# A change to a kernel

A Trainium2 kernel in Tile for eight cores. Each change is traced through the code before it is run; then its result is given, and at the end why.

## The inputs

From the reference program:

~~~python
kernel_name = 'mk_seq_preln_d1_jaxref_r4_aba6a8'
~~~

The reference program's inputs, by name, type and shape, before any split over the cores:

~~~text
L0_attn_x: bfloat16 [8, 1024, 256]
L0_attn_gamma: bfloat16 [256]
L0_attn_Wq: bfloat16 [256, 1024]
L0_attn_Wkv: bfloat16 [256, 2048]
L0_attn_W_bilinear: bfloat16 [16, 64, 64]
L0_attn_Wo: bfloat16 [1024, 256]
L0_ffn_ln1_g: bfloat16 [256]
L0_ffn_ln1_b: bfloat16 [256]
L0_ffn_w1: bfloat16 [1024, 256]
L0_ffn_b1: bfloat16 [1024]
L0_ffn_ln2_g: bfloat16 [1024]
L0_ffn_ln2_b: bfloat16 [1024]
L0_ffn_w2: bfloat16 [256, 1024]
L0_ffn_b2: bfloat16 [256]
~~~

## The kernel

This version passes the check below.

~~~python
import numpy as np
import concourse.bass as bass
import concourse.tile as tile
from concourse import mybir
FP32 = mybir.dt.float32
FP16 = mybir.dt.float16
BF16 = mybir.dt.bfloat16
ACT = mybir.ActivationFunctionType
ALU = mybir.AluOpType
AX = mybir.AxisListType
N = 1024
DIM = 256
NT = 8
NP = 8
EPS = 1e-5
def input_shard_spec():
    return {"L0_attn_x": (("core_a", "core_b", "hbm"), None, None)}
def _tables():
    d = 64
    theta = (1.0 / np.float32(10000.0) ** (np.arange(0, d, 2, dtype=np.float32) / np.float32(d))).astype(np.float32)
    fr = np.arange(N, dtype=np.float32)[:, None] * theta[None, :]
    emb = np.concatenate([fr, fr], axis=-1).astype(np.float32)
    c, s = np.cos(emb).T, np.sin(emb).T
    idx = np.arange(64)
    sgn = np.where(idx % 2 == 0, -1.0, 1.0)[:, None]
    cos2 = np.concatenate([c, c], 0)
    sin_signed = np.concatenate([s * sgn] * 2, 0)
    sin_partner = np.concatenate([s[idx ^ 1] * -sgn] * 2, 0)
    perm = (np.arange(128)[None, :] * 8 + np.arange(8)[:, None]).reshape(-1)
    tab = np.stack([cos2, sin_signed, sin_partner], 1)[:, :, perm].astype(np.float16)
    return tab
def kernel(tc, ins, outs):
    nc = tc.nc
    I = {k[3:]: v[tuple(slice(None) for _ in v.shape)] for k, v in ins.items()}
    out = outs[0]
    tab_np = _tables()
    tab_d = nc.inline_tensor(tab_np, name="rope_tab")
    eye_d = nc.inline_tensor(np.eye(128, dtype=np.float16), name="eye16")
    from contextlib import ExitStack
    with ExitStack() as st:
        cp = st.enter_context(tc.sbuf_pool(name="const", bufs=1))
        wp = st.enter_context(tc.sbuf_pool(name="work", bufs=2))
        dp = st.enter_context(tc.tile_pool(name="dram", bufs=1, space=bass.MemoryType.DRAM))
        psS = st.enter_context(tc.psum_pool(name="psS", bufs=3))
        psM = st.enter_context(tc.psum_pool(name="psM", bufs=2))
        held = [0]
        used = [0]
        def mtile(shape, dt=FP32):
            return psM.tile(shape, dt, name="m", tag="m")
        ET = mybir.EngineType
        st.enter_context(tc.manual_schedule(engines={ET.PE, ET.DVE, ET.Activation, ET.Pool, ET.SP}))
        x_sb = cp.tile([128, NT, DIM], BF16, name="x_sb")
        xv = I["attn_x"][0].rearrange("(p t) d -> p t d", p=128)
        wq = cp.tile([128, 2, 1024], BF16, name="wq")
        wkv = cp.tile([128, 2, 2048], BF16, name="wkv")
        wkv_v = I["attn_Wkv"].rearrange("(c p) n -> p c n", p=128)
        ident = cp.tile([128, 128], FP16, name="ident")
        vecs = cp.tile([128, 6, 2], BF16, name="vecs")
        tab = cp.tile([128, 3, 1024], FP16, name="tab")
        bd = cp.tile([128, NP, 128], BF16, name="bd")
        bdp = cp.tile([128, NP, 128], BF16, name="bdp")
        wo = cp.tile([128, 8, DIM], BF16, name="wo")
        hv = cp.tile([128, 3, 8], BF16, name="hv")
        b2bc = cp.tile([128, DIM], BF16, name="b2bc")
        wt = wp.tile([128, 2, 8, DIM], BF16, name="g", tag="g", bufs=1)
        wz = wp.tile([128, 2, 8, DIM], BF16, name="gq", tag="gq", bufs=1)
        w1t = wt[:, 0].rearrange("p a b -> p (a b)")
        w2t = wt[:, 1].rearrange("p a b -> p (a b)")
        neg = wz[:, 0].rearrange("p a b -> p (a b)")
        nc.sync.dma_start(out=x_sb[:, 0:4], in_=xv[:, 0:4])
        nc.scalar.dma_start(out=x_sb[:, 4:8], in_=xv[:, 4:8])
        nc.gpsimd.dma_start(out=ident[:], in_=eye_d[:, :])
        nc.vector.memset(bd[:], 0.0)
        nc.vector.memset(bdp[:], 0.0)
        nc.gpsimd.dma_start(out=vecs[:, 0, :], in_=I["attn_gamma"].rearrange("(c p) -> p c", p=128), allow_slow_non_contiguous=True)
        nc.sync.dma_start(out=wkv[:, :, 0:1024], in_=wkv_v[:, :, 0:1024])
        nc.scalar.dma_start(out=wq[:], in_=I["attn_Wq"].rearrange("(c p) n -> p c n", p=128))
        nc.sync.dma_start(out=tab[:], in_=tab_d[:, :, :])
        W = I["attn_W_bilinear"]
        for par in range(2):
            o = 64 * par
            wv_ = W[par::2].rearrange("q d e -> d q e")
            (nc.sync if par else nc.scalar).dma_start(out=bd[o:o + 64, :, o:o + 64], in_=wv_)
            (nc.sync if par else nc.scalar).dma_start(out=bdp[o:o + 64:2, :, o:o + 64], in_=wv_[1::2])
            (nc.sync if par else nc.scalar).dma_start(out=bdp[o + 1:o + 64:2, :, o:o + 64], in_=wv_[0::2])
        def late_loads():
            nc.sync.dma_start_transpose(out=w1t.rearrange("p (a b) -> p a b", a=2), in_=I["ffn_w1"])
            nc.sync.dma_start_transpose(out=wt[:, 1], in_=I["ffn_w2"])
        def late_loads2():
            nc.gpsimd.dma_start(out=wkv[:, :, 1024:2048], in_=wkv_v[:, :, 1024:2048])
            nc.gpsimd.dma_start(out=hv[:, 1, :], in_=I["ffn_ln2_g"].rearrange("(c p) -> p c", p=128), allow_slow_non_contiguous=True)
            nc.gpsimd.dma_start(out=hv[:, 2, :], in_=I["ffn_ln2_b"].rearrange("(c p) -> p c", p=128), allow_slow_non_contiguous=True)
            nc.gpsimd.dma_start(out=vecs[:, 1, :], in_=I["ffn_ln1_g"].rearrange("(c p) -> p c", p=128), allow_slow_non_contiguous=True)
            nc.gpsimd.dma_start(out=vecs[:, 2, :], in_=I["ffn_ln1_b"].rearrange("(c p) -> p c", p=128), allow_slow_non_contiguous=True)
            nc.gpsimd.dma_start(out=hv[:, 0, :], in_=I["ffn_b1"].rearrange("(c p) -> p c", p=128), allow_slow_non_contiguous=True)
            nc.gpsimd.dma_start(out=b2bc[:], in_=I["ffn_b2"].partition_broadcast(128))
            nc.gpsimd.dma_start(out=wo[:], in_=I["attn_Wo"].rearrange("(c p) n -> p c n", p=128))
        st6 = cp.tile([128, NT, 6], FP32, name="st6")
        mv = cp.tile([128, NT, 2], FP32, name="mv")
        rr = cp.tile([128, NT], FP32, name="rr")
        xnT = cp.tile([128, 2, N], FP16, name="xnT")
        xh = cp.tile([128, NT, DIM], FP16, name="xh")
        gam = cp.tile([128, 2], FP32, name="gam")
        mhalf = cp.tile([128, NT], FP32, name="mhalf")
        nc.gpsimd.memset(mhalf[:], -0.5)
        nc.gpsimd.tensor_copy(out=gam[:], in_=vecs[:, 0, :])
        def double_rstd(r, var, n):
            nc.gpsimd.tensor_scalar(out=r, in0=var, scalar1=1.0 + EPS, scalar2=EPS * EPS, op0=ALU.mult, op1=ALU.add)
            nc.gpsimd.tensor_tensor(out=r, in0=r, in1=mhalf[:, 0:n], op=ALU.pow)
        for h in range(2):
            for t in range(4 * h, 4 * h + 4):
                nc.vector.bn_stats(out=st6[:, t, :], in_=x_sb[:, t, :])
                nc.vector.bn_aggr(out=mv[:, t, :], in_=st6[:, t, :])
            double_rstd(rr[:, 4 * h:4 * h + 4], mv[:, 4 * h:4 * h + 4, 1], 4)
        for h in range(2):
            for t in range(4 * h, 4 * h + 4):
                nc.vector.tensor_scalar(out=xh[:, t, :], in0=x_sb[:, t, :], scalar1=mv[:, t, 0:1],
                                        scalar2=rr[:, t:t + 1], op0=ALU.subtract, op1=ALU.mult)
            for c in range(2):
                pt = mtile([128, 512], FP16)
                for i in range(4):
                    t = 4 * h + i
                    nc.tensor.transpose(out=pt[:, i * 128:(i + 1) * 128], in_=xh[:, t, c * 128:(c + 1) * 128], identity=ident[:])
                if c == 0:
                    nc.vector.tensor_scalar(out=xnT[:, c, h * 512:(h + 1) * 512], in0=pt[:], scalar1=gam[:, c:c + 1], scalar2=None, op0=ALU.mult)
                else:
                    nc.scalar.activation(out=xnT[:, c, h * 512:(h + 1) * 512], in_=pt[:], func=ACT.Copy, scale=gam[:, c:c + 1])
        kt = cp.tile([128, NP, N], FP16, name="kt")
        va = cp.tile([128, NT, 16, 65], FP16, name="va")
        qz = [cp.tile([128, 2, 512], FP16, name=f"qz{p}") for p in range(NP)]
        def qz_zero(p, e):
            e.memset(qz[p][64:128, 0, :], 0.0)
            e.memset(qz[p][0:64, 1, :], 0.0)
        def g_k(p):
            kraw = wp.tile([128, N], FP16, name="kraw")
            for j in range(2):
                while held[0] or used[0]:
                    yield
                ps = mtile([128, 512])
                used[0] = 1
                for c in range(2):
                    nc.tensor.matmul(ps[:], wkv[:, c, p * 128:(p + 1) * 128], xnT[:, c, j * 512:(j + 1) * 512], start=c == 0, stop=c == 1)
                nc.scalar.copy(out=kraw[:, j * 512:(j + 1) * 512], in_=ps[:])
                yield
            kc = wp.tile([128, N], FP16, name="kc")
            ks = wp.tile([128, N], FP16, name="ks")
            for j in range(2):
                s = slice(j * 512, (j + 1) * 512)
                e = nc.vector if p == 0 else nc.gpsimd
                e.tensor_tensor(out=kc[:, s], in0=kraw[:, s], in1=tab[:, 0, s], op=ALU.mult)
                e.tensor_tensor(out=ks[:, s], in0=kraw[:, s], in1=tab[:, 2, s], op=ALU.mult)
            yield
            yield
            yield
            for j in range(2):
                while held[0] or used[0]:
                    yield
                ps = mtile([128, 512])
                used[0] = 1
                nc.tensor.matmul(ps[:], bd[:, p, :], kc[:, j * 512:(j + 1) * 512], start=True, stop=False)
                nc.tensor.matmul(ps[:], bdp[:, p, :], ks[:, j * 512:(j + 1) * 512], start=False, stop=True)
                nc.scalar.mul(out=kt[:, p, j * 512:(j + 1) * 512], in_=ps[:], mul=0.125)
                yield
        def g_v(p):
            for tb in range(2):
                while held[0] or used[0]:
                    yield
                ps = mtile([128, 4, 128])
                used[0] = 1
                for i in range(4):
                    t = tb * 4 + i
                    for c in range(2):
                        nc.tensor.matmul(ps[:, i, :], xnT[:, c, t * 128:(t + 1) * 128],
                                         wkv[:, c, 1024 + p * 128:1024 + (p + 1) * 128], start=c == 0, stop=c == 1)
                nc.scalar.copy(out=va[:, tb * 4:(tb + 1) * 4, 2 * p:2 * p + 2, 0:64],
                               in_=ps[:].rearrange("p i (h d) -> p i h d", h=2))
                yield
        def g_q(p, half):
            o = half * 512
            while held[0] or used[0]:
                yield
            ps = mtile([128, 512])
            used[0] = 1
            for c in range(2):
                nc.tensor.matmul(ps[:], wq[:, c, p * 128:(p + 1) * 128], xnT[:, c, o:o + 512], start=c == 0, stop=c == 1)
            qraw = wp.tile([128, 512], FP16, name="qraw")
            nc.scalar.copy(out=qraw[:], in_=ps[:])
            yield
            qsw = wp.tile([128, 512], FP16, name="qsw")
            nc.sync.dma_start(out=qsw[0:128:2, :], in_=qraw[1:128:2, :])
            nc.sync.dma_start(out=qsw[1:128:2, :], in_=qraw[0:128:2, :])
            qa = wp.tile([128, 512], FP16, name="qa")
            eq = nc.vector if (p, half) == (0, 0) else nc.gpsimd
            eq.tensor_tensor(out=qa[:], in0=qraw[:], in1=tab[:, 0, o:o + 512], op=ALU.mult)
            yield
            yield
            qb = wp.tile([128, 512], FP16, name="qb")
            eq.tensor_tensor(out=qb[:], in0=qsw[:], in1=tab[:, 1, o:o + 512], op=ALU.mult)
            if half == 0 and p > 0:
                qz_zero(p, nc.gpsimd)
            yield
            yield
            yield
            yield
            for par in range(2):
                s = slice(64 * par, 64 * par + 64)
                nc.vector.tensor_tensor(out=qz[p][s, par, :], in0=qa[s, :], in1=qb[s, :], op=ALU.add)
            yield
        w1q = cp.tile([128, 2, 1024], BF16, name="w1q")
        gp = cp.tile([128, 8, 256], FP16, name="gp")
        b1f = cp.tile([128, 8], FP32, name="b1f")
        g1s = cp.tile([128, 2, 2], FP32, name="g1s")
        dbc = cp.tile([128, DIM], FP32, name="dbc")
        sc = cp.tile([128, 8], FP32, name="sc")
        ones_bf = cp.tile([128, 1], BF16, name="ones_bf")
        ones16c = cp.tile([128, 1], FP16, name="ones16c")
        onesf = cp.tile([128, 128], FP32, name="onesf")
        ones16 = cp.tile([128, 128], FP16, name="ones16")
        ab = cp.tile([128, 2], FP32, name="ab")
        mn = cp.tile([128, 2], FP32, name="mn")
        g2f = cp.tile([128, 8, 1], FP32, name="g2f")
        def g_prep():
            nc.gpsimd.memset(ones_bf[:], 1.0 / 1024)
            nc.gpsimd.memset(ones16c[:], 1.0 / 1024)
            nc.gpsimd.memset(onesf[:], 1.0)
            nc.gpsimd.memset(ones16[:], 1.0 / 1024)
            nc.gpsimd.tensor_copy(out=b1f[:], in_=hv[:, 0, :])
            nc.gpsimd.tensor_copy(out=g2f[:, :, 0], in_=hv[:, 1, :])
            bb = wp.tile([128, 8, 128], BF16, name="bb", tag="aT")
            nc.gpsimd.tensor_copy(out=bb[:], in_=hv[:, 2, :].unsqueeze(2).to_broadcast([128, 8, 128]))
            while held[0] or used[0]:
                yield
            pm = mtile([128, 2])
            used[0] = 1
            held[0] = 1
            nc.tensor.matmul(pm[:], onesf[:], ab[:], start=True, stop=True)
            yield
            nc.vector.tensor_scalar(out=mn[:], in0=pm[:], scalar1=1.0 / (1024 * 256), scalar2=EPS, op0=ALU.mult, op1=ALU.max)
            held[0] = 0
            nc.vector.reciprocal(out=sc[:, 0:2], in_=mn[:])
            nc.vector.reciprocal(out=sc[:, 2:4], in_=sc[:, 0:2])
            yield
            nc.gpsimd.tensor_scalar(out=sc[:, 4:5], in0=sc[:, 1:2], scalar1=sc[:, 1:2], scalar2=-1.0, op0=ALU.mult, op1=ALU.mult)
            nc.gpsimd.tensor_scalar(out=sc[:, 5:6], in0=sc[:, 4:5], scalar1=-EPS, scalar2=None, op0=ALU.mult)
            nc.gpsimd.tensor_scalar(out=g1s[:, 0, :], in0=vecs[:, 1, :], scalar1=sc[:, 2:3], scalar2=None, op0=ALU.mult)
            nc.gpsimd.tensor_scalar(out=g1s[:, 1, :], in0=vecs[:, 2, :], scalar1=sc[:, 2:3], scalar2=None, op0=ALU.mult)
            for src, dst, k in ((w2t, wz[:, 1].rearrange("p a b -> p (a b)"), 1),
                                (w1t, w1q[:].rearrange("p a b -> p (a b)"), 0)):
                nc.vector.tensor_scalar(out=neg, in0=src, scalar1=sc[:, k:k + 1], scalar2=-0.5, op0=ALU.mult, op1=ALU.is_lt)
                yield
                nc.vector.tensor_scalar(out=dst, in0=src, scalar1=sc[:, k:k + 1], scalar2=0.5, op0=ALU.mult, op1=ALU.is_gt)
                yield
                nc.vector.tensor_tensor(out=dst, in0=dst, in1=neg, op=ALU.subtract)
                yield
            w2q = wz[:, 1]
            g2 = xh
            for c in range(8):
                nc.vector.tensor_scalar(out=g2[:, c, :], in0=w2q[:, c, :], scalar1=g2f[:, c, :], scalar2=None, op0=ALU.mult)
                if c % 4 == 3:
                    yield
            yield
            while held[0] or used[0]:
                yield
            pc = mtile([128, DIM])
            used[0] = 1
            held[0] = 1
            for c in range(8):
                nc.tensor.matmul(pc[:], ones16[:], g2[:, c, :], start=c == 0, stop=c == 7)
            yield
            csum = wp.tile([128, DIM], FP16, name="csum", tag="qraw")
            nc.vector.tensor_copy(out=csum[:], in_=pc[:])
            held[0] = 0
            yield
            for c in range(8):
                nc.vector.tensor_tensor(out=gp[:, c, 0:DIM], in0=g2[:, c, :], in1=csum[:], op=ALU.subtract)
                if c % 2 == 1:
                    yield
            while held[0] or used[0]:
                yield
            pd = mtile([128, DIM])
            used[0] = 1
            held[0] = 1
            for c in range(8):
                nc.tensor.matmul(pd[:], bb[:, c, :], w2q[:, c, :], start=c == 0, stop=c == 7)
            yield
            nc.vector.scalar_tensor_tensor(out=dbc[:], in0=pd[:], scalar=sc[:, 3:4], in1=b2bc[:], op0=ALU.mult, op1=ALU.add)
            held[0] = 0
            yield
        SENDS = ((0, 4), (4, 6), (6, 7), (7, 8))
        every = [dp.tile([8, 128, t1 - t0, DIM], BF16, name=f"every{t0}") for t0, t1 in SENDS]
        obuf = cp.tile([128, NT, DIM], BF16, name="obuf")
        x1d = {}
        posted = set()
        out_ready = set()
        normed = set()
        def g_post(t, attn, hslot, hTt):
            aT = wp.tile([128, 8, 128], FP16, name="aT", tag="aT")
            nc.sync.dma_start_transpose(out=aT[:], in_=attn[:])
            yield
            yield
            yield
            yield
            while held[0] or used[0]:
                yield
            py = mtile([128, DIM])
            held[0] = 1
            used[0] = 1
            for c in range(8):
                nc.tensor.matmul(py[:], aT[:, c, :], wo[:, c, :], start=c == 0, stop=c == 7)
            yield
            x1 = wp.tile([128, DIM], FP32, name="x1")
            nc.vector.tensor_tensor(out=x1[:], in0=py[:], in1=x_sb[:, t, :], op=ALU.add)
            held[0] = 0
            s6 = wp.tile([128, 6], FP32, name="s6")
            m2 = wp.tile([128, 2], FP32, name="m2")
            r2 = wp.tile([128, 1], FP32, name="r2")
            nc.vector.bn_stats(out=s6[:], in_=x1[:])
            nc.vector.bn_aggr(out=m2[:], in_=s6[:])
            double_rstd(r2[:], m2[:, 1:2], 1)
            yield
            xd = wp.tile([128, DIM], FP32, name="xd", bufs=5)
            nc.gpsimd.tensor_tensor(out=xd[:], in0=x1[:], in1=dbc[:], op=ALU.add)
            x1d[t] = xd
            yield
            xh1 = wp.tile([128, DIM], FP16, name="xh1")
            nc.vector.tensor_scalar(out=xh1[:], in0=x1[:], scalar1=m2[:, 0:1], scalar2=r2[:], op0=ALU.subtract, op1=ALU.mult)
            yield
            while held[0] or used[0]:
                yield
            pt = mtile([128, 2, 128], FP16)
            used[0] = 1
            for c in range(2):
                nc.tensor.transpose(out=pt[:, c, :], in_=xh1[:, c * 128:(c + 1) * 128], identity=ident[:])
            for c in range(2):
                o = hTt[:, c, hslot * 128:(hslot + 1) * 128]
                nc.scalar.activation(out=o, in_=pt[:, c, :], func=ACT.Identity,
                                     scale=g1s[:, 0, c:c + 1], bias=g1s[:, 1, c:c + 1])
            posted.add(t)
            yield
        def g_ffn(tiles, hTt):
            n = 128 * len(tiles)
            while not posted.issuperset(tiles):
                yield
            g = wp.tile([128, 8, 512], FP16, name="g", tag="g", bufs=1)
            gq = wp.tile([128, 8, 512], BF16, name="gq", tag="gq", bufs=1)
            while held[0] or used[0]:
                yield
            for hc in range(8):
                ph = mtile([128, 512])
                used[0] = 1
                for c in range(2):
                    nc.tensor.matmul(ph[:, 0:n], w1q[:, c, hc * 128:(hc + 1) * 128], hTt[:, c, 0:n], start=c == 0, stop=c == 1)
                nc.scalar.activation(out=g[:, hc, 0:n], in_=ph[:, 0:n], func=ACT.Gelu, bias=b1f[:, hc:hc + 1])
                nc.gpsimd.tensor_tensor(out=gq[:, hc, 0:n], in0=g[:, hc, 0:n], in1=g[:, hc, 0:n], op=ALU.mult)
            yield
            yield
            for i, t in enumerate(tiles):
                s = slice(i * 128, (i + 1) * 128)
                while held[0] or used[0]:
                    yield
                pq = mtile([128, 2])
                held[0] = 1
                used[0] = 1
                for hc in range(8):
                    nc.tensor.matmul(pq[:, 0:1], g[:, hc, s], ones16c[:], start=hc == 0, stop=hc == 7)
                for hc in range(8):
                    nc.tensor.matmul(pq[:, 1:2], gq[:, hc, s], ones_bf[:], start=hc == 0, stop=hc == 7)
                yield
                q = wp.tile([128, 4], FP32, name="q4")
                nc.vector.tensor_copy(out=q[:, 0:2], in_=pq[:])
                held[0] = 0
                nc.vector.scalar_tensor_tensor(out=q[:, 2:3], in0=q[:, 0:1], scalar=q[:, 0:1], in1=q[:, 1:2], op0=ALU.mult, op1=ALU.subtract)
                nc.vector.tensor_scalar(out=q[:, 1:2], in0=q[:, 2:3], scalar1=sc[:, 4:5], scalar2=sc[:, 5:6], op0=ALU.mult, op1=ALU.add)
                nc.gpsimd.tensor_tensor(out=q[:, 3:4], in0=q[:, 1:2], in1=mhalf[:, 0:1], op=ALU.pow)
                while held[0] or used[0]:
                    yield
                po = mtile([128, 256])
                held[0] = 1
                used[0] = 1
                for hc in range(8):
                    nc.tensor.matmul(po[:], g[:, hc, s], gp[:, hc, :], start=hc == 0, stop=hc == 7)
                yield
                nc.vector.scalar_tensor_tensor(out=obuf[:, t, :], in0=po[:], scalar=q[:, 3:4], in1=x1d[t][:], op0=ALU.mult, op1=ALU.add)
                held[0] = 0
                out_ready.add(t)
                yield
        attn = {t: cp.tile([128, 1024], FP16, name=f"attn{t}") for t in range(6)}
        attn[6], attn[7] = attn[0], attn[1]
        hA = cp.tile([128, 2, 512], FP16, name="hA")
        hB = cp.tile([128, 2, 512], FP16, name="hB")
        units = [(p, t) for p in range(NP) for t in range(4)] + [(p, t) for t in range(4, 8) for p in range(NP)]
        LAG = 5
        starts = {}
        def at(slot, gen):
            starts.setdefault(slot, []).append(gen)
        gk = {p: g_k(p) for p in range(NP)}
        gq_ = {(p, h): g_q(p, h) for p in range(NP) for h in range(2)}
        gv = {p: g_v(p) for p in range(NP)}
        for p in range(NP):
            b = 8 * p
            at(max(b - 16, 0), gk[p])
            at(max(b - 14, 0), gq_[p, 0])
            at(max(b - 4, 0), gv[p])
            at(b + 12 if p < 7 else 57, gq_[p, 1])
        at(10, g_prep())
        for i in range(4):
            at(2 * (28 + i + LAG) + 3, g_post(i, attn[i], i, hA))
        at(86, g_ffn([0, 1, 2, 3], hA))
        for i in range(4, 6):
            at(2 * (8 * i + 7 + LAG) + 3, g_post(i, attn[i], i - 4, hB))
        Pt, Ss, Os = {}, {}, {}
        def finish(g):
            if g in active:
                active.remove(g)
            used[0] = 0
            for _ in g:
                used[0] = 0
        def qk(s):
            p, t = units[s // 2]
            if s % 2 == 0:
                finish(gk[p])
                finish(gq_[p, t // 4])
            par, tl = s % 2, t % 4
            S = psS.tile([128, N], FP32, name="S", tag="S")
            Ss[s] = S
            for j in range(2):
                nc.tensor.matmul(S[:, j * 512:(j + 1) * 512], qz[p][:, par, tl * 128:(tl + 1) * 128],
                                 kt[:, p, j * 512:(j + 1) * 512], start=True, stop=True)
        def soft(s):
            u, par = s // 2, s % 2
            if par == 0:
                Pt[u] = wp.tile([128, 2, N], FP16, name="P", tag="P", bufs=3)
            P, S = Pt[u], Ss.pop(s)
            nm = wp.tile([128, 1], FP32, name="nm", bufs=6)
            nc.vector.tensor_reduce(out=nm[:], in_=S[:], axis=AX.X, op=ALU.max, negate=True)
            nc.scalar.activation(out=P[:, par, :], in_=S[:], func=ACT.Exp, bias=nm[:, 0:1])
            if par == 1:
                PT = wp.tile([128, 16, 128], FP16, name="PT", tag="PT", bufs=6)
                nc.sync.dma_start_transpose(out=PT[:], in_=P[:].rearrange("p a n -> p (a n)"))
                Pt[u] = PT
        def pv(s, wide=False):
            u, par = s // 2, s % 2
            p, t = units[u]
            if par == 0:
                if wide:
                    Os[u] = psS.tile([128, N], FP32, name="S", tag="S")[:, 0:130].rearrange("p (h d) -> p h d", h=2)
                else:
                    Os[u] = mtile([128, 2, 65])
            PT, O = Pt[u], Os[u]
            for c in range(8):
                nc.tensor.matmul(O[:, par, :], PT[:, par * 8 + c, :], va[:, c, 2 * p + par, :], start=c == 0, stop=c == 7)
            if par == 1:
                Pt.pop(u)
        def norm(u):
            p, t = units[u]
            O = Os.pop(u)
            rc = wp.tile([128, 2, 1], FP32, name="rc", bufs=4)
            nc.vector.reciprocal(out=rc[:], in_=O[:, :, 64:65])
            nc.vector.tensor_tensor(out=attn[t][:, p * 128:(p + 1) * 128].rearrange("p (h d) -> p h d", h=2),
                                    in0=O[:, :, 0:64], in1=rc[:].to_broadcast([128, 2, 64]), op=ALU.mult)
            normed.add((p, t))
        active = []
        k0, q0 = gk[0], gq_[0, 0]
        def step(g):
            used[0] = 0
            next(g)
        step(q0)
        step(k0)
        step(k0)
        qz_zero(0, nc.vector)
        step(k0)
        step(q0)
        late_loads()
        late_loads2()
        step(k0)
        step(k0)
        step(k0)
        step(k0)
        junk = wz[:, 1].rearrange("p a b -> p (a b)")
        step(q0)
        step(q0)
        for k in range(2):
            nc.scalar.activation(out=junk, in_=wt[:, k].rearrange("p a b -> p (a b)"), func=ACT.Abs, accum_out=ab[:, k:k + 1])
        finish(q0)
        finish(k0)
        nc.gpsimd.memset(va[:, :, :, 64:65], 1.0)
        qk(0)
        qk(1)
        for g in (gk[1], gq_[1, 0]):
            active.append(g)
        def slot(s):
            used[0] = 0
            if s >= 2 * LAG + 2 and s % 2 == 0 and s // 2 - LAG - 1 < 64:
                norm(s // 2 - LAG - 1)
            active.extend(g for g in starts.pop(s, []) if g not in active)
            for g in list(active):
                try:
                    next(g)
                except StopIteration:
                    active.remove(g)
            if 0 <= s - 2 * LAG < 128:
                pv(s - 2 * LAG)
            if s + 2 < 128:
                qk(s + 2)
            if s < 128:
                soft(s)
        ov = out.rearrange("b (p t) d -> b p t d", p=128)
        is0 = nc.sync.partition_id() == 0
        groups = [list(range(8))]
        def send(cc, sem, k):
            t0, t1 = SENDS[k]
            e = every[k]
            inc = cc.remote_dma_broadcast_einops(e[:].rearrange("r p t d -> r p (t d)"), obuf[:, t0:t1, :].rearrange("p t d -> p (t d)"),
                                                 remote_sem=sem, repeat="R p f -> S R p f")
            cc.wait_inc(sem, inc, acquire=[e[:]])
        def store(k, r=slice(0, 8)):
            t0, t1 = SENDS[k]
            nc.sync.dma_start(out=ov[r, :, t0:t1, :], in_=every[k][r], cond=is0)
        def g_storeA():
            for r in range(8):
                store(0, slice(r, r + 1))
                yield
        ffn45 = g_ffn([4, 5], hB)
        for s in range(128):
            if s >= 112 and ffn45 is not None and posted.issuperset((4, 5)):
                with tc.collective(replica_groups=groups, shared_outs=[every[0][:]], sems=1) as cc:
                    send(cc, cc.sems[0], 0)
                active.append(ffn45)
                ffn45 = None
                at(s + 4, g_storeA())
            slot(s)
        assert ffn45 is None and not starts
        for g in list(active):
            finish(g)
        def post_ln(t, py):
            x1 = wp.tile([128, DIM], FP32, name="x1")
            nc.vector.tensor_tensor(out=x1[:], in0=py[:], in1=x_sb[:, t, :], op=ALU.add)
            s6 = wp.tile([128, 6], FP32, name="s6")
            m2 = wp.tile([128, 2], FP32, name="m2")
            r2 = wp.tile([128, 1], FP32, name="r2")
            nc.vector.bn_stats(out=s6[:], in_=x1[:])
            nc.vector.bn_aggr(out=m2[:], in_=s6[:])
            double_rstd(r2[:], m2[:, 1:2], 1)
            return x1, m2, r2
        def post_xh(t, x1, m2, r2):
            xh1 = wp.tile([128, DIM], FP16, name="xh1")
            nc.vector.tensor_scalar(out=xh1[:], in0=x1[:], scalar1=m2[:, 0:1], scalar2=r2[:], op0=ALU.subtract, op1=ALU.mult)
            pt = mtile([128, 2, 128], FP16)
            for c in range(2):
                nc.tensor.transpose(out=pt[:, c, :], in_=xh1[:, c * 128:(c + 1) * 128], identity=ident[:])
            o = hB[:, :, (t - 4) * 128:(t - 3) * 128]
            nc.vector.tensor_scalar(out=o[:, 0], in0=pt[:, 0, :], scalar1=g1s[:, 0, 0:1], scalar2=g1s[:, 1, 0:1], op0=ALU.mult, op1=ALU.add)
            nc.scalar.activation(out=o[:, 1], in_=pt[:, 1, :], func=ACT.Identity, scale=g1s[:, 0, 1:2], bias=g1s[:, 1, 1:2])
        def post_xd(t, x1):
            xd = wp.tile([128, DIM], FP32, name="xd", bufs=5)
            nc.vector.tensor_tensor(out=xd[:], in0=x1[:], in1=dbc[:], op=ALU.add)
            x1d[t] = xd
        gt = wp.tile([128, 8, 512], FP16, name="g", tag="g", bufs=1)
        gqt = wp.tile([128, 8, 512], BF16, name="gq", tag="gq", bufs=1)
        def ffn_up(t):
            i = t - 6
            gs = slice(i * 128, (i + 1) * 128)
            S = psS.tile([128, N], FP32, name="S", tag="S")
            for hc in range(8):
                for c in range(2):
                    nc.tensor.matmul(S[:, hc * 128:(hc + 1) * 128], w1q[:, c, hc * 128:(hc + 1) * 128],
                                     hB[:, c, (t - 4) * 128:(t - 3) * 128], start=c == 0, stop=c == 1)
            for hc in range(8):
                nc.scalar.activation(out=gt[:, hc, gs], in_=S[:, hc * 128:(hc + 1) * 128], func=ACT.Gelu, bias=b1f[:, hc:hc + 1])
            for h in range(2):
                nc.vector.tensor_tensor(out=gqt[:, 4 * h:4 * h + 4, gs], in0=gt[:, 4 * h:4 * h + 4, gs], in1=gt[:, 4 * h:4 * h + 4, gs], op=ALU.mult)
        def ffn_down(t):
            i = t - 6
            gs = slice(i * 128, (i + 1) * 128)
            W = psS.tile([128, N], FP32, name="S", tag="S")
            pq, po = W[:, 0:2], W[:, 512:768]
            for hc in range(8):
                nc.tensor.matmul(pq[:, 0:1], gt[:, hc, gs], ones16c[:], start=hc == 0, stop=hc == 7)
            for hc in range(8):
                nc.tensor.matmul(pq[:, 1:2], gqt[:, hc, gs], ones_bf[:], start=hc == 0, stop=hc == 7)
            for hc in range(8):
                nc.tensor.matmul(po, gt[:, hc, gs], gp[:, hc, :], start=hc == 0, stop=hc == 7)
            return pq, po
        def ffn_scale(pq):
            q = wp.tile([128, 4], FP32, name="q4")
            nc.vector.tensor_copy(out=q[:, 0:2], in_=pq)
            nc.vector.scalar_tensor_tensor(out=q[:, 2:3], in0=q[:, 0:1], scalar=q[:, 0:1], in1=q[:, 1:2], op0=ALU.mult, op1=ALU.subtract)
            nc.vector.tensor_scalar(out=q[:, 1:2], in0=q[:, 2:3], scalar1=sc[:, 4:5], scalar2=sc[:, 5:6], op0=ALU.mult, op1=ALU.add)
            nc.gpsimd.tensor_tensor(out=q[:, 3:4], in0=q[:, 1:2], in1=mhalf[:, 0:1], op=ALU.pow)
            return q
        def ffn_out(t, po, q):
            nc.vector.scalar_tensor_tensor(out=obuf[:, t, :], in0=po, scalar=q[:, 3:4], in1=x1d[t][:], op0=ALU.mult, op1=ALU.add)
        u0 = 64 - LAG
        aT6 = wp.tile([128, 8, 128], FP16, name="aT", tag="aT")
        nc.scalar.activation(out=sc[:, 6:7], in_=sc[:, 0:1], func=ACT.Gelu)
        norm(u0 - 1)
        for u in range(u0, u0 + 2):
            pv(2 * u)
            pv(2 * u + 1)
            norm(u)
        pt6 = psS.tile([128, N], FP32, name="S", tag="S")[:, 0:512].bitcast(FP16).rearrange("p (c n) -> p c n", c=8)
        for c in range(8):
            nc.tensor.transpose(out=pt6[:, c, :], in_=attn[6][:, c * 128:(c + 1) * 128], identity=ident[:])
        nc.scalar.copy(out=aT6[:], in_=pt6)
        py6 = mtile([128, DIM])
        for c in range(8):
            nc.tensor.matmul(py6[:], aT6[:, c, :], wo[:, c, :], start=c == 0, stop=c == 7)
        ln6 = post_ln(6, py6)
        for u in range(u0 + 2, 63):
            pv(2 * u, wide=True)
            pv(2 * u + 1)
            norm(u)
        post_xh(6, *ln6)
        post_xd(6, ln6[0])
        aT7 = wp.tile([128, 8, 128], FP16, name="aT", tag="aT")
        pt7 = mtile([128, 8, 128], FP16)
        for c in range(7):
            nc.tensor.transpose(out=pt7[:, c, :], in_=attn[7][:, c * 128:(c + 1) * 128], identity=ident[:])
        nc.scalar.copy(out=aT7[:, 0:7, :], in_=pt7[:, 0:7, :])
        cc_ctx = tc.collective(replica_groups=groups, shared_outs=[e[:] for e in every[1:]], sems=3)
        with cc_ctx as cc:
            send(cc, cc.sems[0], 1)
            store(1)
            ffn_up(6)
            pv(126)
            pv(127)
            norm(63)
            pt8 = mtile([128, 128], FP16)
            nc.tensor.transpose(out=pt8[:], in_=attn[7][:, 896:1024], identity=ident[:])
            nc.vector.tensor_copy(out=aT7[:, 7, :], in_=pt8[:])
            py7 = mtile([128, DIM])
            for c in range(8):
                nc.tensor.matmul(py7[:], aT7[:, c, :], wo[:, c, :], start=c == 0, stop=c == 7)
            pq6, po6 = ffn_down(6)
            ln7 = post_ln(7, py7)
            q6 = ffn_scale(pq6)
            post_xh(7, *ln7)
            post_xd(7, ln7[0])
            ffn_out(6, po6, q6)
            send(cc, cc.sems[1], 2)
            store(2)
            ffn_up(7)
            pq7, po7 = ffn_down(7)
            q7 = ffn_scale(pq7)
            ffn_out(7, po7, q7)
            send(cc, cc.sems[2], 3)
            store(3)
~~~

## The check

Each version is built for the chip and then run in the instruction-level simulator with its race detector on. The run must end, and the outputs must be finite and agree with the reference within bounds. A version can fail by a data race, a semaphore race, a deadlock, NaN or inf, wrong values, a read of memory that it has not written, or a refusal by the build. The simulator fills memory that was never written with NaN and refuses most reads of bytes that still belong to an earlier tile. Tile gives a tile its slot at its first write; tiles of one tag take their slots in the order in which the code first writes them, while other ready work may be reordered; a deadlock over slots is found when the kernel is built. The race detector takes semaphore waits and drains, with what follows from them, as order. Queue order serves between TensorE's matmuls and transposes, except in the row-tile case below; on another engine it does not order a compute instruction's write after an earlier compute instruction's read, whatever the distance. It also counts as data races, when nothing orders them, two engines on one PSUM bank and 32-partition quadrant, reads included; two matmuls from different row tiles of one tiling mode into one bank and quadrant; and two Pool instructions in which different Q7 cores both read or both write the same 16 partitions, the cores being counted from each operand's start partition. A wait on an engine's compute instruction covers its earlier compute instructions. Most reads of SBUF or PSUM bytes last written under another tensor's name are refused, padding included.

## Change 1, to the kernel above

~~~diff
--- before.py
+++ after.py
@@ -127,10 +127,11 @@
                     nc.scalar.activation(out=xnT[:, c, h * 512:(h + 1) * 512], in_=pt[:], func=ACT.Copy, scale=gam[:, c:c + 1])
         kt = cp.tile([128, NP, N], FP16, name="kt")
         va = cp.tile([128, NT, 16, 65], FP16, name="va")
-        qz = [cp.tile([128, 2, 512], FP16, name=f"qz{p}") for p in range(NP)]
-        def qz_zero(p, e):
-            e.memset(qz[p][64:128, 0, :], 0.0)
-            e.memset(qz[p][0:64, 1, :], 0.0)
+        qzt = cp.tile([128, NP, 2, 512], FP16, name="qz")
+        qz = [qzt[:, p] for p in range(NP)]
+        nc.gpsimd.memset(qzt[64:128, :, 0, :], 0.0)
+        nc.gpsimd.memset(qzt[0:64, :, 1, :], 0.0)
+        nc.gpsimd.memset(va[:, :, :, 64:65], 1.0)
         def g_k(p):
             kraw = wp.tile([128, N], FP16, name="kraw")
             for j in range(2):
@@ -194,10 +195,11 @@
             eq.tensor_tensor(out=qa[:], in0=qraw[:], in1=tab[:, 0, o:o + 512], op=ALU.mult)
             yield
             yield
+            yield
+            yield
+            yield
             qb = wp.tile([128, 512], FP16, name="qb")
             eq.tensor_tensor(out=qb[:], in0=qsw[:], in1=tab[:, 1, o:o + 512], op=ALU.mult)
-            if half == 0 and p > 0:
-                qz_zero(p, nc.gpsimd)
             yield
             yield
             yield
@@ -295,7 +297,7 @@
         normed = set()
         def g_post(t, attn, hslot, hTt):
             aT = wp.tile([128, 8, 128], FP16, name="aT", tag="aT")
-            nc.sync.dma_start_transpose(out=aT[:], in_=attn[:])
+            nc.sync.dma_start_transpose(out=aT[:], in_=attn)
             yield
             yield
             yield
@@ -384,8 +386,10 @@
                 held[0] = 0
                 out_ready.add(t)
                 yield
-        attn = {t: cp.tile([128, 1024], FP16, name=f"attn{t}") for t in range(6)}
-        attn[6], attn[7] = attn[0], attn[1]
+        attA = cp.tile([128, 4, 1024], FP16, name="attA")
+        attn = {t: cp.tile([128, 1024], FP16, name=f"attn{t}") for t in range(4, 8)}
+        for t in range(4):
+            attn[t] = attA[:, t]
         hA = cp.tile([128, 2, 512], FP16, name="hA")
         hB = cp.tile([128, 2, 512], FP16, name="hB")
         units = [(p, t) for p in range(NP) for t in range(4)] + [(p, t) for t in range(4, 8) for p in range(NP)]
@@ -399,15 +403,15 @@
         for p in range(NP):
             b = 8 * p
             at(max(b - 16, 0), gk[p])
-            at(max(b - 14, 0), gq_[p, 0])
+            at(max(b - 19, 0), gq_[p, 0])
             at(max(b - 4, 0), gv[p])
             at(b + 12 if p < 7 else 57, gq_[p, 1])
         at(10, g_prep())
         for i in range(4):
-            at(2 * (28 + i + LAG) + 3, g_post(i, attn[i], i, hA))
+            at(2 * (28 + i + LAG) + 3, g_post(i, attn[i][:] if i >= 4 else attn[i], i, hA))
         at(86, g_ffn([0, 1, 2, 3], hA))
         for i in range(4, 6):
-            at(2 * (8 * i + 7 + LAG) + 3, g_post(i, attn[i], i - 4, hB))
+            at(2 * (8 * i + 7 + LAG) + 3, g_post(i, attn[i][:], i - 4, hB))
         Pt, Ss, Os = {}, {}, {}
         def finish(g):
             if g in active:
@@ -426,39 +430,46 @@
             for j in range(2):
                 nc.tensor.matmul(S[:, j * 512:(j + 1) * 512], qz[p][:, par, tl * 128:(tl + 1) * 128],
                                  kt[:, p, j * 512:(j + 1) * 512], start=True, stop=True)
-        def soft(s):
+        nms = {}
+        def soft_max(s):
+            nm = nms[s] = wp.tile([128, 1], FP32, name="nm", bufs=6)
+            nc.vector.tensor_reduce(out=nm[:], in_=Ss[s][:], axis=AX.X, op=ALU.max, negate=True)
+        def soft_exp(s):
             u, par = s // 2, s % 2
             if par == 0:
                 Pt[u] = wp.tile([128, 2, N], FP16, name="P", tag="P", bufs=3)
             P, S = Pt[u], Ss.pop(s)
-            nm = wp.tile([128, 1], FP32, name="nm", bufs=6)
-            nc.vector.tensor_reduce(out=nm[:], in_=S[:], axis=AX.X, op=ALU.max, negate=True)
-            nc.scalar.activation(out=P[:, par, :], in_=S[:], func=ACT.Exp, bias=nm[:, 0:1])
+            nc.scalar.activation(out=P[:, par, :], in_=S[:], func=ACT.Exp, bias=nms.pop(s)[:, 0:1])
             if par == 1:
                 PT = wp.tile([128, 16, 128], FP16, name="PT", tag="PT", bufs=6)
                 nc.sync.dma_start_transpose(out=PT[:], in_=P[:].rearrange("p a n -> p (a n)"))
                 Pt[u] = PT
-        def pv(s, wide=False):
+        def pv(s):
             u, par = s // 2, s % 2
             p, t = units[u]
-            if par == 0:
-                if wide:
-                    Os[u] = psS.tile([128, N], FP32, name="S", tag="S")[:, 0:130].rearrange("p (h d) -> p h d", h=2)
-                else:
-                    Os[u] = mtile([128, 2, 65])
-            PT, O = Pt[u], Os[u]
+            if par == 0 and u % 2 == 0:
+                Os[u // 2] = mtile([128, 2, 2, 65])
+            PT, O = Pt[u], Os[u // 2]
             for c in range(8):
-                nc.tensor.matmul(O[:, par, :], PT[:, par * 8 + c, :], va[:, c, 2 * p + par, :], start=c == 0, stop=c == 7)
+                nc.tensor.matmul(O[:, u % 2, par, :], PT[:, par * 8 + c, :], va[:, c, 2 * p + par, :], start=c == 0, stop=c == 7)
             if par == 1:
                 Pt.pop(u)
-        def norm(u):
-            p, t = units[u]
-            O = Os.pop(u)
-            rc = wp.tile([128, 2, 1], FP32, name="rc", bufs=4)
-            nc.vector.reciprocal(out=rc[:], in_=O[:, :, 64:65])
-            nc.vector.tensor_tensor(out=attn[t][:, p * 128:(p + 1) * 128].rearrange("p (h d) -> p h d", h=2),
-                                    in0=O[:, :, 0:64], in1=rc[:].to_broadcast([128, 2, 64]), op=ALU.mult)
-            normed.add((p, t))
+        rcs = {}
+        def norm_r(w):
+            rcs[w] = wp.tile([128, 2, 2, 1], FP32, name="rc", bufs=3)
+            nc.vector.reciprocal(out=rcs[w][:], in_=Os[w][:, :, :, 64:65])
+        def norm_m(w):
+            O = Os.pop(w)
+            rc = rcs.pop(w)
+            (p, t), (p2, t2) = units[2 * w], units[2 * w + 1]
+            if t == t2:
+                nc.vector.tensor_tensor(out=attn[t][:, p * 128:(p + 2) * 128].rearrange("p (a h d) -> p a h d", a=2, h=2),
+                                        in0=O[:, :, :, 0:64], in1=rc[:].to_broadcast([128, 2, 2, 64]), op=ALU.mult)
+            else:
+                nc.vector.tensor_tensor(out=attA[:, t:t + 2, p * 128:(p + 1) * 128].rearrange("p a (h d) -> p a h d", h=2),
+                                        in0=O[:, :, :, 0:64], in1=rc[:].to_broadcast([128, 2, 2, 64]), op=ALU.mult)
+            for v in (2 * w, 2 * w + 1):
+                normed.add(units[v])
         active = []
         k0, q0 = gk[0], gq_[0, 0]
         def step(g):
@@ -467,7 +478,6 @@
         step(q0)
         step(k0)
         step(k0)
-        qz_zero(0, nc.vector)
         step(k0)
         step(q0)
         late_loads()
@@ -477,33 +487,38 @@
         step(k0)
         step(k0)
         junk = wz[:, 1].rearrange("p a b -> p (a b)")
-        step(q0)
-        step(q0)
+        for _ in range(5):
+            step(q0)
         for k in range(2):
             nc.scalar.activation(out=junk, in_=wt[:, k].rearrange("p a b -> p (a b)"), func=ACT.Abs, accum_out=ab[:, k:k + 1])
         finish(q0)
         finish(k0)
-        nc.gpsimd.memset(va[:, :, :, 64:65], 1.0)
         qk(0)
         qk(1)
-        for g in (gk[1], gq_[1, 0]):
+        for g in (gq_[1, 0], gk[1], gq_[2, 0]):
             active.append(g)
         def slot(s):
             used[0] = 0
-            if s >= 2 * LAG + 2 and s % 2 == 0 and s // 2 - LAG - 1 < 64:
-                norm(s // 2 - LAG - 1)
+            w = (s - 2 * LAG) // 4 - 1
+            due = (s - 2 * LAG) % 4 == 0 and w >= 0
+            if due:
+                norm_r(w)
             active.extend(g for g in starts.pop(s, []) if g not in active)
+            if due:
+                soft_max(s)
+                norm_m(w)
             for g in list(active):
                 try:
                     next(g)
                 except StopIteration:
                     active.remove(g)
+            if not due:
+                soft_max(s)
+            soft_exp(s)
+            if s + 2 < 128:
+                qk(s + 2)
             if 0 <= s - 2 * LAG < 128:
                 pv(s - 2 * LAG)
-            if s + 2 < 128:
-                qk(s + 2)
-            if s < 128:
-                soft(s)
         ov = out.rearrange("b (p t) d -> b p t d", p=128)
         is0 = nc.sync.partition_id() == 0
         groups = [list(range(8))]
@@ -534,7 +549,7 @@
             finish(g)
         def post_ln(t, py):
             x1 = wp.tile([128, DIM], FP32, name="x1")
-            nc.vector.tensor_tensor(out=x1[:], in0=py[:], in1=x_sb[:, t, :], op=ALU.add)
+            nc.vector.tensor_tensor(out=x1[:], in0=py, in1=x_sb[:, t, :], op=ALU.add)
             s6 = wp.tile([128, 6], FP32, name="s6")
             m2 = wp.tile([128, 2], FP32, name="m2")
             r2 = wp.tile([128, 1], FP32, name="r2")
@@ -590,33 +605,33 @@
             return q
         def ffn_out(t, po, q):
             nc.vector.scalar_tensor_tensor(out=obuf[:, t, :], in0=po, scalar=q[:, 3:4], in1=x1d[t][:], op0=ALU.mult, op1=ALU.add)
-        u0 = 64 - LAG
         aT6 = wp.tile([128, 8, 128], FP16, name="aT", tag="aT")
         nc.scalar.activation(out=sc[:, 6:7], in_=sc[:, 0:1], func=ACT.Gelu)
-        norm(u0 - 1)
-        for u in range(u0, u0 + 2):
-            pv(2 * u)
-            pv(2 * u + 1)
-            norm(u)
-        pt6 = psS.tile([128, N], FP32, name="S", tag="S")[:, 0:512].bitcast(FP16).rearrange("p (c n) -> p c n", c=8)
-        for c in range(8):
-            nc.tensor.transpose(out=pt6[:, c, :], in_=attn[6][:, c * 128:(c + 1) * 128], identity=ident[:])
-        nc.scalar.copy(out=aT6[:], in_=pt6)
-        py6 = mtile([128, DIM])
-        for c in range(8):
-            nc.tensor.matmul(py6[:], aT6[:, c, :], wo[:, c, :], start=c == 0, stop=c == 7)
-        ln6 = post_ln(6, py6)
-        for u in range(u0 + 2, 63):
-            pv(2 * u, wide=True)
-            pv(2 * u + 1)
-            norm(u)
+        def norm(w):
+            norm_r(w)
+            norm_m(w)
+        for v in range(128 - 2 * LAG, 126):
+            w = (v // 2) // 2
+            if v % 4 == 0 and v > 128 - 2 * LAG and w - 1 in Os:
+                norm(w - 1)
+            pv(v)
+            if v == 121:
+                pt6 = psS.tile([128, N], FP32, name="S", tag="S")[:, 0:512].bitcast(FP16).rearrange("p (c n) -> p c n", c=8)
+                for c in range(8):
+                    nc.tensor.transpose(out=pt6[:, c, :], in_=attn[6][:, c * 128:(c + 1) * 128], identity=ident[:])
+                nc.scalar.copy(out=aT6[:], in_=pt6)
+            if v == 123:
+                py6 = psS.tile([128, N], FP32, name="S", tag="S")[:, 0:DIM]
+                for c in range(8):
+                    nc.tensor.matmul(py6, aT6[:, c, :], wo[:, c, :], start=c == 0, stop=c == 7)
+                ln6 = post_ln(6, py6)
         post_xh(6, *ln6)
         post_xd(6, ln6[0])
         aT7 = wp.tile([128, 8, 128], FP16, name="aT", tag="aT")
         pt7 = mtile([128, 8, 128], FP16)
-        for c in range(7):
+        for c in range(6):
             nc.tensor.transpose(out=pt7[:, c, :], in_=attn[7][:, c * 128:(c + 1) * 128], identity=ident[:])
-        nc.scalar.copy(out=aT7[:, 0:7, :], in_=pt7[:, 0:7, :])
+        nc.scalar.copy(out=aT7[:, 0:6, :], in_=pt7[:, 0:6, :])
         cc_ctx = tc.collective(replica_groups=groups, shared_outs=[e[:] for e in every[1:]], sems=3)
         with cc_ctx as cc:
             send(cc, cc.sems[0], 1)
@@ -624,15 +639,16 @@
             ffn_up(6)
             pv(126)
             pv(127)
-            norm(63)
-            pt8 = mtile([128, 128], FP16)
-            nc.tensor.transpose(out=pt8[:], in_=attn[7][:, 896:1024], identity=ident[:])
-            nc.vector.tensor_copy(out=aT7[:, 7, :], in_=pt8[:])
+            norm(31)
+            pt8 = mtile([128, 2, 128], FP16)
+            for c in range(2):
+                nc.tensor.transpose(out=pt8[:, c, :], in_=attn[7][:, 768 + c * 128:896 + c * 128], identity=ident[:])
+            nc.vector.tensor_copy(out=aT7[:, 6:8, :], in_=pt8[:])
             py7 = mtile([128, DIM])
             for c in range(8):
                 nc.tensor.matmul(py7[:], aT7[:, c, :], wo[:, c, :], start=c == 0, stop=c == 7)
             pq6, po6 = ffn_down(6)
-            ln7 = post_ln(7, py7)
+            ln7 = post_ln(7, py7[:])
             q6 = ffn_scale(pq6)
             post_xh(7, *ln7)
             post_xd(7, ln7[0])
~~~

### Trace

1. Hunks in order.
 - qz: eight tiles become one `qzt` [128,8,2,512] with views. Two Pool memsets zero the off-diagonal halves, and the va ones memset moves to the front.
 - g_q: three more yields before `qb`; `qz_zero` removed.
 - g_post: `in_=attn` instead of `attn[:]`.
 - attn: `attA` [128,4,1024] holds t=0..3; tiles 4..7 are separate.
 - Starts: `gq_[p, 0]` moves from b-14 to b-19. The g_post starts keep their slots, with view arguments.
 - soft is split into soft_max and soft_exp.
 - pv: O becomes [128,2,2,65], tag m, one per two units. norm becomes norm_r and norm_m over pairs w.
 - Prologue and slot(): reordered, with a `due` test.
 - Tail: loop over v, pt6 and py6 in psS, pt8 with two blocks, aT7 split 6/2.

2. qz zeroes. The memsets write `qzt[64:128, :, 0, :]` and `qzt[0:64, :, 1, :]`. The adds write `qz[p][s, par, :]` with s = 0:64 for par 0 and 64:128 for par 1. So each half is written once, by one of the two. Both memsets precede every `qk` in the code, and Tile derives the edge to the matmul. The two Pool memsets name different bytes, and no other Pool instruction names qzt. The va ones fill column 64 only, while ACT writes columns 0:64. Nothing wrong here.

3. SBUF. attn grows from 6 to 8 times 2048 B, so 4096 B, and the sum is needed.
 - Const pool: x_sb 4096, wq 4096, wkv 8192, tab 6144, bd and bdp 4096, wo 4096, xnT and xh 8192, kt 16384, va 16640, qz 16384, w1q and gp 8192, obuf 4096, attn 16384, hA and hB 4096, small ones about 3100. About 124180 B.
 - Work pool: g and gq 16384, kraw/kc/ks 12288, the four q tags 8192, aT 4096, x1 2048, xd 5120, xh1 1024, P 12288, PT 24576, small about 180. About 86190 B.
 - Total about 210370 B, plus some 540 B if small tiles are padded to 32 B. The Trainium skill's SBUF page gives about 208 KiB usable, 212992 B. It fits, by about 2 KB.

4. PSUM. S takes two banks, times 3, plus two m banks: eight. O is 260 fp32 = 1040 B, one bank. Its four groups run one after another, each closed before the next `start`. The PSUM page says `first_mm` clears bits and not data, so finished groups keep their values. O for w is allocated at slot 10+4w and read at slot 14+4w before the next pv, so one O and at most one held tile are alive. Two m slots suffice.

5. Could the earlier g_q starts lock up the two-buffer tags? qa lives from a generator's call 2 to its call 11. With one m tile per slot in list order, gq1 gets its tile at slot 0, gq2 at 3, gq3 at 11, gq_[0,1] at 21, gq4 at 22, gq_[1,1] at 30, gq5 at 31, gq_[2,1] at 37. At slot 38 gq_[2,1] writes a third qa on Pool while gq_[1,1] and gq5 still hold theirs. gq5's adds come at the end of slot 38 through `finish(gq_[p, t // 4])`, on DVE. They need its qb, issued on Pool at slot 37, ahead of the blocked write. Pool stalls, but no cycle forms. qsw ends at call 7 (slots 36 and 37), so the SP queue is not blocked there either.

6. Does `finish` spin on `held`? It would need a generator still wanting an m tile while held is 1. g_prep holds at slots 16, 27 and 33. The finishes in question fall at slots 14, 22, 30 and 38, with held at 0. No spin.

7. Pair layout in norm_m. For w=0 the units are (0,0),(0,1): t differs, and `attA[:, t:t+2, p*128:(p+1)*128]` matches O's index u%2. For w=16 the units are (0,4),(1,4): equal t, with columns p*128 to (p+2)*128. Only O is a PSUM input, and the output has three free dims. The shapes agree.

8. When is each attn column written, against its reader? norm_m(w) runs when `(s - 2 * LAG) % 4 == 0`, with `w = (s - 2 * LAG) // 4 - 1`, so at slot 14+4w.
 - First: w=0 at slot 14, after pv(0..3) at slots 10..13.
 - Middle: w=14 covers units 28 and 29, which are (7,0) and (7,1). pv(56..59) run in slots 66..69, and norm_m(14) in slot 70. Check: (70-10)//4-1 = 14.
 - Before the change, norm(28) ran at s//2-6 = 28, slot 68.
 - The reader g_post(0) starts at `2 * (28 + i + LAG) + 3` = 69, unchanged. Its first call issues `nc.sync.dma_start_transpose(out=aT[:], in_=attn)` at once, with no yield ahead and no test of `normed`.

 So in slot 69 the transpose reads all 1024 columns of attA[:,0], while columns 896:1024 get their first and only write in slot 70.

9. Does something else close it? `normed.add(units[v])` records, but no printed line reads the set. Slot 69 is not due, since 59 % 4 = 3. The read precedes the write in the code, so Tile makes the write wait for the read, the wrong way round. attA lies in the bufs=1 const pool, and no memset covers it. The 128 columns for p=7 are therefore unwritten when the transfer reads them.

10. The other readers.
 - i=1: starts at 71, after slot 70; fine.
 - i=2: starts at 73, but units 30 and 31 are w=15, slot 74; the same fault.
 - i=3: 75, fine.
 - i=4: 91 against w=19 at slot 90; fine.
 - i=5: 107 against w=23 at slot 106; fine.

 Tiles 0 and 2 are thus hit, both in the first ffn batch.

11. Tail, briefly. Slot 126 norms w=28. v=118 and 119 finish w=29, normed at v=120; w=30 is normed at v=124, and w=31 by `norm(31)`. attn[6] ends with unit 55, w=27, at slot 122, before pt6 reads it. aT7 blocks 0..5 need w up to 30, and blocks 6 and 7 come from pt8 after norm(31). Sound.

12. Weighing. The stall at slot 38 costs time only. The read in slot 69 is certain on every schedule, because dependencies follow code order. It takes never-written bytes, NaN in the simulator. The forecast is a failed run at the first g_post transpose: a read of unwritten memory, with NaN as the other name it could be reported under.

Verdict before the run: it reads memory that it has not written, or goes out of bounds (chance of passing: 4 in 100).

### Result

The version read memory that it had not written, or went out of bounds.

~~~text
concourse.bass_interp.WorkerFailure: Worker process crashed during simulation: 1 (exit code 1), 2 (exit code 1), 3 (exit code 1), 4 (exit code 1), 5 (exit code 1), 6 (exit code 1), 7 (exit code 1), 8 (exit code 1)
Worker 1 raised RuntimeError: Attempt to read data for sbuf tensor attA_223 (id: 43) accessed memory that's partially uninitialized
(The other workers' errors are in this exception's `raised`, and on stderr.)
~~~

## Trying a fix

Steps 8 to 10 found this. The message's partially uninitialized `attA` is the tile whose last 128 columns for t=0 arrive in slot 70, after the read in slot 69; t=2 has the same gap, 73 against 74. The four starts must follow their pair's `norm_m`.

~~~diff
--- before.py
+++ after.py
@@ -409,5 +409,5 @@
         at(10, g_prep())
         for i in range(4):
-            at(2 * (28 + i + LAG) + 3, g_post(i, attn[i][:] if i >= 4 else attn[i], i, hA))
+            at(2 * (28 + i + LAG) + 5, g_post(i, attn[i][:] if i >= 4 else attn[i], i, hA))
         at(86, g_ffn([0, 1, 2, 3], hA))
         for i in range(4, 6):
~~~

Starts become 71, 73, 75 and 77, behind the writes of slots 70 and 74. Shifting all four keeps their mutual order, so the two `aT` and `x1` buffers rotate as before. By count the last `posted.add` falls in slot 85, before `g_ffn` at 86, and one O tile beside one held tile still fits. No space is added. What remains is a race or a wrong value that the crash hid, since the simulation never reached the tail. Chance of passing: 85 in 100.

The patched version passed the check.

The run confirms the cause and the patch: each transpose in `g_post` now follows the last write of its `attA` tile; the patched version was not run on a chip. That cures the fault and keeps the pairing. It also moves the starts of tiles 1 and 3, which were already late enough, giving up two slots of early start, though it keeps the spacing of the four. The run does not prove that shift necessary.

## Why change 1 failed

Two rules decide: Tile's dependencies follow code order, so a write placed later waits for the read, and the check fails most reads of memory that was never written, this transfer's among them.

In the kernel before, these lines were protected by fixed slots alone: `norm(28)` ran in slot 68 and `norm(30)` in slot 72, each one slot ahead of its reader.

A chip would be harmed too: the transpose would carry whatever SBUF held into `aT` and, through the matmul with `wo`, into the output (not run).

The trace in hindsight. The verdict before the run was right, and steps 8 to 10 decided it. Step 10's second case is real too; the patched version has neither.

Step 5 is false in "gq_[0,1] at 21", "gq_[1,1] at 30" and "gq_[2,1] at 37". `starts[12]`, `starts[20]` and `starts[28]` list the `gq_[p, 1]` generator before `gv`, so the tiles come at 17, 25 and 35. "At slot 38 gq_[2,1] writes a third qa" is false: its `qa` comes in slot 36, after the adds of gq_[1,1] in slot 35, so "while gq_[1,1] and gq5 still hold theirs" is false too. The first `qa` to be written as a third is that of gq_[1,1] in slot 26, waiting for the adds of gq_[0,1] in slot 27. Step 12 repeats "The stall at slot 38". "(slots 36 and 37)" is false for the same reason: the `qb` of gq_[1,1] comes in slot 31, and only that of gq5 in slot 37.

Step 2's "each half is written once" is false for the halves that the adds write: `g_q(p, 0)` and `g_q(p, 1)` both write `qz[p][s, par, :]`, so those are written twice, without harm. The pass of the patched version settles the doubts about space, PSUM slots and lock-up.

To carry over. When a change groups a producer's steps, as pairing the norms does here, recompute the slot of each last write and compare it with every fixed start slot of its readers, for both members of the pair.
